# A change to a kernel

A Trainium2 kernel in Tile for eight cores. Each change is traced through the code before it is run; then its result is given, and at the end why.

## The inputs

From the reference program:

~~~python
kernel_name = 'mk_flamingo_gated_d1_seqx_r8_45d129'
~~~

The reference program's inputs, by name, type and shape, before any split over the cores:

~~~text
x: bfloat16 [2, 256, 256]
ctx_512: bfloat16 [2, 512, 64]
g_xattn: bfloat16 [1]
g_ffn: bfloat16 [1]
L0_xattn_Wq: bfloat16 [2048, 256]
L0_xattn_w_kc_q: bfloat16 [16, 128, 192]
L0_xattn_w_kc_kv: bfloat16 [16, 128, 64]
L0_xattn_W_qr: bfloat16 [16, 192, 64]
L0_xattn_W_kr: bfloat16 [16, 64, 64]
L0_xattn_Wo: bfloat16 [256, 2048]
L0_ffn_gate_w: bfloat16 [64, 256]
L0_ffn_gu_w: bfloat16 [64, 128, 256]
L0_ffn_dp_w: bfloat16 [64, 256, 64]
L0_ffn_sh_gate_w: bfloat16 [64, 256]
L0_ffn_sh_up_w: bfloat16 [64, 256]
L0_ffn_sh_down_w: bfloat16 [256, 64]
L0_ffn_sh_gate1_w: bfloat16 [1, 256]
~~~

## The kernel

This version passes the check below.

~~~python
import numpy as np
from concourse import mybir
from concourse.masks import make_identity
AF = mybir.ActivationFunctionType
ALU = mybir.AluOpType
AX = mybir.AxisListType
BF = mybir.dt.bfloat16
F32 = mybir.dt.float32
ALL = ("core_a", "core_b", "hbm")
def input_shard_spec():
    return {
        "x": ("core_a", ("core_b", "hbm"), None),
        "ctx_512": ("core_a", None, None),
        "L0_xattn_Wq": (ALL, None),
        "L0_xattn_w_kc_q": (ALL, None, None),
        "L0_xattn_w_kc_kv": (ALL, None, None),
        "L0_xattn_W_qr": (ALL, None, None),
        "L0_xattn_W_kr": (ALL, None, None),
        "L0_xattn_Wo": (None, ALL),
        "L0_ffn_gu_w": (ALL, None, None),
        "L0_ffn_dp_w": (ALL, None, None),
    }
def rope_table():
    d = np.arange(0, 64, 2, dtype=np.float32)
    inv = 1.0 / 10000.0 ** (d / 64)
    t = np.arange(512, dtype=np.float32)
    fr = t[:, None] * inv[None, :].astype(np.float32)
    sin, cos = np.sin(fr), np.cos(fr)
    sin[:, :16] *= -1.0
    tab = np.stack([cos.reshape(128, 4, 32), sin.reshape(128, 4, 32)], axis=1)
    return np.ascontiguousarray(tab.astype(np.float32)).reshape(128, 256)
ENG = mybir.EngineType
def kernel(tc, ins, outs):
    nc = tc.nc
    tab_d = nc.inline_tensor(rope_table(), name="rope_tab")
    with tc.sbuf_pool(name="sb", bufs=1) as sb, tc.psum_pool(name="ps", bufs=1) as ps:
        with tc.manual_schedule(engines={ENG.PE, ENG.DVE, ENG.Activation, ENG.Pool, ENG.SP}):
            body(tc, nc, ins, outs[0], tab_d, sb, ps)
def body(tc, nc, ins, out, tab_d, sb, ps):
    V, A, G, T = nc.vector, nc.scalar, nc.gpsimd, nc.tensor
    mm = T.matmul
    def S(shape, dt, name):
        return sb.tile(shape, dt, name=name)
    cnt = [0]
    def P(bank, shape=(128, 512), dt=F32):
        cnt[0] += 1
        return ps.tile(list(shape), dt, tag=f"b{bank}", bufs=1, name=f"p{bank}_{cnt[0]}")
    x_own = S([64, 260], BF, "x_own")
    ctx = S([128, 4, 64], BF, "ctx")
    tab = S([128, 2, 4, 32], F32, "tab")
    wq = S([128, 2, 256], BF, "wq")
    wkq = S([128, 2, 192], BF, "wkq")
    wkv = S([128, 2, 64], BF, "wkv")
    wqr = S([96, 2, 2, 64], BF, "wqr")
    wkr = S([64, 2, 64], BF, "wkr")
    wo = S([128, 2, 256], BF, "wo")
    s1 = S([128, 256], BF, "s1")
    s2 = S([65, 256], BF, "s2")
    shd = S([128, 2, 64], BF, "shd")
    guw = S([128, 8, 256], BF, "guw")
    dpw = S([128, 2, 8, 64], BF, "dpw")
    gx = S([128, 2], BF, "gx")
    D1, D2 = nc.sync.dma_start, nc.scalar.dma_start
    A.preload_act_table_set("natural_log_exp_and_others")
    D1(out=x_own[:, 0:256], in_=ins["x"][0])
    D2(out=wqr[:], in_=ins["L0_xattn_W_qr"][:].rearrange("h (c p) r -> p h c r", c=2))
    D1(out=wkr[:], in_=ins["L0_xattn_W_kr"][:].rearrange("h d r -> d h r"))
    D2(out=wkq[:], in_=ins["L0_xattn_w_kc_q"][:].rearrange("h k q -> k h q"))
    D1(out=wq[:], in_=ins["L0_xattn_Wq"][:].rearrange("(h k) d -> k h d", h=2))
    D2(out=ctx[:], in_=ins["ctx_512"][0].rearrange("(p j) d -> p j d", j=4))
    D1(out=tab[:].rearrange("p a j d -> p (a j d)"), in_=tab_d[:])
    D1(out=wo[:], in_=ins["L0_xattn_Wo"][:].rearrange("(c n) k -> n c k", c=2))
    D1(out=gx[:, 0:1], in_=ins["g_xattn"][:].unsqueeze(0).to_broadcast([128, 1]))
    D1(out=gx[:, 1:2], in_=ins["g_ffn"][:].unsqueeze(0).to_broadcast([128, 1]))
    for k in range(2):
        D1(out=guw[:, 4 * k:4 * k + 4], in_=ins["L0_ffn_gu_w"][4 * k:4 * k + 4].rearrange("e i d -> i e d"))
    D1(out=wkv[:], in_=ins["L0_xattn_w_kc_kv"][:].rearrange("h k d -> k h d"))
    D1(out=s1[0:64, :], in_=ins["L0_ffn_gate_w"][:])
    D1(out=s1[64:128, :], in_=ins["L0_ffn_sh_gate_w"][:])
    D1(out=s2[0:64, :], in_=ins["L0_ffn_sh_up_w"][:])
    D1(out=s2[64:65, :], in_=ins["L0_ffn_sh_gate1_w"][:])
    D1(out=shd[:], in_=ins["L0_ffn_sh_down_w"][:].rearrange("(c p) i -> p c i", c=2))
    for c in range(2):
        D1(out=dpw[:, c], in_=ins["L0_ffn_dp_w"][:, 128 * c:128 * c + 128, :].rearrange("e p i -> p e i"))
    ident = S([128, 128], BF, "ident")
    ident2 = S([128, 64], BF, "ident2")
    ones = S([128, 128], BF, "ones")
    sel = S([128, 4, 128], BF, "sel")
    selt = S([128, 4, 64], BF, "selt")
    i16 = S([128, 16], BF, "i16")
    eps = S([128, 1], F32, "eps")
    wtr = S([128, 8, 64], BF, "wtr")
    q0 = S([128, 8, 64], BF, "q0")
    q1 = S([128, 8, 64], BF, "q1")
    ka0 = S([128, 4, 128], BF, "ka0")
    ka1 = S([128, 4, 128], BF, "ka1")
    kv = S([128, 4, 132], BF, "kv")
    dum = S([128, 512], BF, "dum")
    xnT_all = S([128, 8, 2, 64], BF, "xnT_all")
    o_all = S([128, 8, 260], BF, "o_all")
    xn1T_all = S([128, 8, 2, 64], BF, "xn1T_all")
    rec = S([128, 4, 256], BF, "rec")
    fin_all = S([64, 8, 256], BF, "fin_all")
    V.memset(dum[:], 0.0)
    V.memset(eps[:], 1e-5)
    V.memset(x_own[:, 256:260], 0.0)
    make_identity(nc, ident[:])
    def dummy(n, cols=512, bank=7):
        pd = P(bank)
        for _ in range(n):
            mm(pd[:, 0:cols], dum[:, 0:128], dum[:, 0:cols], start=True, stop=True)
    with tc.collective(
        replica_groups=[list(range(8))],
        shared_outs=[xnT_all[:], o_all[:], xn1T_all[:], rec[:], fin_all[:], q0[0:64], q1[64:128], wtr[0:8]],
        sems=10,
    ) as cc:
        sems = cc.sems
        bc = cc.remote_dma_broadcast_einops
        G.memset(ka0[64:128], 1.0)
        G.memset(ka1[0:64], 1.0)
        G.memset(kv[:, :, 128:129], 1.0)
        G.memset(ones[:], 1.0 / 256)
        G.memset(wtr[:], 0.0)
        dummy(7)
        st = S([64, 6], F32, "st")
        ag = S([64, 2], F32, "ag")
        lv = S([64, 2], F32, "lv")
        V.bn_stats(st[:], x_own[:, 0:256])
        V.bn_aggr(ag[:], st[:])
        A.activation(lv[:, 0:1], ag[:, 1:2], AF.Ln, bias=eps[0:64])
        A.activation(lv[:, 1:2], lv[:, 0:1], AF.Exp, scale=-0.5)
        xc = S([64, 256], BF, "xc")
        V.tensor_scalar(xc[:], x_own[:, 0:256], ag[:, 0:1], None, op0=ALU.subtract)
        dg = S([64, 64], BF, "dg")
        V.tensor_scalar(dg[:], ident[0:64, 0:64], lv[:, 1:2], None, op0=ALU.mult)
        wT = S([64, 512], BF, "wT")
        pw = P(2, (64, 512), BF)
        for h in range(2):
            for c in range(2):
                T.transpose(pw[:, 192 * h + 96 * c:192 * h + 96 * c + 96], wqr[:, h, c, :], ident[0:96, 0:96])
        for h in range(2):
            T.transpose(pw[:, 384 + 64 * h:448 + 64 * h], wkr[:, h, :], ident[0:64, 0:64])
        pt = P(6, (128, 2, 64))
        for c in range(2):
            mm(pt[:, c], xc[:, 128 * c:128 * c + 128], dg[:], start=True, stop=True)
        xT = S([128, 2, 64], BF, "xT")
        A.copy(wT[:], pw[:])
        V.tensor_copy(xT[:], pt[:])
        bc(xnT_all[:], xT[:], remote_sem=sems[0], repeat="R p c t -> S p R c t")
        r1 = S([128, 4, 64], F32, "r1")
        r2 = S([128, 4, 64], F32, "r2")
        def pairs(ap):
            return ap.rearrange("p j (a b) -> p j a b", b=2)
        def dup(ap, n):
            return ap.unsqueeze(3).to_broadcast([128, 4, n, 2])
        G.tensor_tensor(pairs(r1[:]), pairs(ctx[:]), dup(tab[:, 0], 32), op=ALU.mult)
        G.tensor_tensor(i16[:], ident[:, 0:16], ident[:, 16:32], op=ALU.add)
        for k in range(2, 8):
            G.tensor_tensor(i16[:], i16[:], ident[:, 16 * k:16 * k + 16], op=ALU.add)
        G.memset(selt[:], 0.0)
        for t in range(4):
            G.tensor_copy(selt[:, t, 16 * t:16 * t + 16], i16[:])
        t1 = S([96, 2, 2, 256], BF, "t1")
        p1 = [P(0, (96, 2, 256)), P(1, (96, 2, 256))]
        for h in range(2):
            for c in range(2):
                mm(p1[h][:, c], wkq[:, h, 96 * c:96 * c + 96], wq[:, h, :], start=True, stop=True)
        p2 = P(3, (96, 2, 2, 64))
        for h in range(2):
            for c in range(2):
                mm(p2[:, h, c], wT[:, 192 * h + 96 * c:192 * h + 96 * c + 96], wT[:, 384 + 64 * h:448 + 64 * h], start=True, stop=True)
        bcw = S([96, 2, 2, 64], BF, "bcw")
        A.copy(t1[:, 0], p1[0][:])
        V.tensor_copy(t1[:, 1], p1[1][:])
        A.copy(bcw[:], p2[:])
        V.tensor_tensor(pairs(r2[:, :, 0:32]), pairs(ctx[:, :, 32:64]), dup(tab[:, 1, :, 0:16], 16), op=ALU.mult)
        V.tensor_tensor(pairs(r2[:, :, 32:64]), pairs(ctx[:, :, 0:32]), dup(tab[:, 1, :, 16:32], 16), op=ALU.mult)
        p3 = [P(4, (128, 2, 64)), P(5, (128, 2, 64))]
        mh = S([128, 2, 128], BF, "mh")
        for c in range(2):
            for h in range(2):
                for k in range(2):
                    mm(p3[c][:, h], t1[:, h, k, 128 * c:128 * c + 128], bcw[:, h, k, :], start=(k == 0), stop=(k == 1))
        A.copy(mh[:, 0].rearrange("p (h k) -> p h k", h=2), p3[0][:])
        V.tensor_copy(mh[:, 1].rearrange("p (h k) -> p h k", h=2), p3[1][:])
        V.tensor_tensor(kv[:, :, 0:64], r1[:], r2[:], op=ALU.add)
        V.tensor_copy(kv[:, :, 64:128], kv[:, :, 0:64])
        cc.wait_inc(sems[0], 16, acquire=[xnT_all[:]])
        pqs = [P(0, (128, 4, 64)), P(1, (128, 4, 64))]
        for k in range(2):
            for c in range(2):
                mm(pqs[k][:], mh[:, c, :], xnT_all[:, 4 * k:4 * k + 4, c, :], start=(c == 0), stop=(c == 1))
        qs = S([128, 8, 64], BF, "qs")
        V.tensor_copy(qs[:, 0:4], pqs[0][:])
        A.copy(qs[:, 4:8], pqs[1][:])
        bc(q0[0:64], qs[0:64], remote_sem=sems[1], rearrange="R p S t -> S p R t")
        bc(q1[64:128], qs[64:128], remote_sem=sems[2], rearrange="R p S t -> S p R t")
        G.tensor_tensor(ident2[:], ident[:, 0:64], ident[:, 64:128], op=ALU.add)
        pkv = P(2, (128, 4, 128), BF)
        for j in range(4):
            T.transpose(pkv[:, j], kv[:, j, 0:128], ident[:])
        V.tensor_copy(ka0[0:64], pkv[0:64])
        A.copy(ka1[64:128], pkv[64:128])
        ga = S([128, 12], F32, "ga")
        tg = S([128, 2], F32, "tg")
        A.activation(ga[:, 0:2], gx[:], AF.Abs)
        A.activation(ga[:, 2:4], ga[:, 0:2], AF.Exp, scale=-2.0)
        A.activation(ga[:, 4:6], gx[:], AF.Sign)
        A.activation(ga[:, 6:8], ga[:, 2:4], AF.Ln, bias=1.0)
        A.activation(ga[:, 8:10], ga[:, 6:8], AF.Exp, scale=-1.0)
        G.tensor_tensor(ga[:, 10:12], ga[:, 2:4], ga[:, 4:6], op=ALU.mult)
        G.tensor_tensor(ga[:, 10:12], ga[:, 4:6], ga[:, 10:12], op=ALU.subtract)
        G.tensor_tensor(tg[:], ga[:, 10:12], ga[:, 8:10], op=ALU.mult)
        po = P(3, (128, 2, 2, 128), BF)
        pm = P(6, (128, 2))
        for h in range(2):
            for c in range(2):
                T.transpose(po[:, h, c], wo[:, c, 128 * h:128 * h + 128], ident[:])
            for c in range(2):
                mm(pm[:, h:h + 1], wo[:, c, 128 * h:128 * h + 128], ones[:, 0:1], start=(c == 0), stop=(c == 1))
        woT = S([128, 2, 260], BF, "woT")
        wom = S([128, 2], F32, "wom")
        V.tensor_copy(wom[:], pm[:])
        V.tensor_copy(woT[:, :, 256:257], wom[:].unsqueeze(2))
        for h in range(2):
            V.tensor_scalar(woT[:, h, 0:256], po[:, h].rearrange("p c n -> p (c n)"), wom[:, h:h + 1], None, op0=ALU.subtract)
        guT = S([128, 4, 2, 2, 128], BF, "guT")
        dT = S([128, 4, 2, 128], BF, "dT")
        ws = S([128, 2, 193], BF, "ws")
        shdT = S([64, 2, 128], BF, "shdT")
        def prep_gu(p, bank, eng):
            pw = P(bank, (128, 2, 2, 128), BF)
            for e in range(2):
                for c in range(2):
                    T.transpose(pw[:, e, c], guw[:, 2 * p + e, 128 * c:128 * c + 128], ident[:])
            eng(guT[:, p].rearrange("p c g (e i) -> p e (c g) i", e=2), pw[:].rearrange("p e c (g i) -> p e (c g) i", g=2))
        def prep_d(c, bank, eng):
            pw = P(bank, (128, 4, 128), BF)
            for p in range(4):
                T.transpose(pw[:, p], dpw[:, c, 2 * p:2 * p + 2, :].rearrange("p e i -> p (e i)"), ident[:])
            eng(dT[:, :, c, :], pw[:])
        def prep_s(bank, eng):
            pw = P(bank, (128, 1024), BF)
            for c in range(2):
                T.transpose(pw[:, 256 * c:256 * c + 128], s1[:, 128 * c:128 * c + 128], ident[:])
                T.transpose(pw[:, 256 * c + 128:256 * c + 193], s2[:, 128 * c:128 * c + 128], ident[0:65, 0:65])
                T.transpose(pw[0:64, 512 + 128 * c:640 + 128 * c], shd[:, c, :], ident[:])
            eng(ws[:], pw[:, 0:512].rearrange("p (c n) -> p c n", c=2)[:, :, 0:193])
            eng(shdT[:].rearrange("p c n -> p (c n)"), pw[0:64, 512:768])
        prep_gu(0, 5, A.copy)
        cc.wait_inc(sems[1], 16, acquire=[q0[0:64]])
        cc.wait_inc(sems[2], 16, acquire=[q1[64:128]])
        nm = S([128, 8], F32, "nm")
        ctxn = S([128, 4, 2, 64], BF, "ctxn")
        ctxT = S([128, 4, 128], BF, "ctxT")
        ex = S([128, 4, 2, 4, 128], BF, "ex")
        def scores(r):
            pa = P(r % 3)
            mm(pa[64:128], q0[0:64, r, :], ka0[0:64].rearrange("p j l -> p (j l)"), start=True, stop=True)
            mm(pa[0:64], q1[64:128, r, :], ka1[64:128].rearrange("p j l -> p (j l)"), start=True, stop=True)
            V.tensor_reduce(nm[:, r:r + 1], pa[:], axis=AX.X, op=ALU.max, negate=True)
        def diag(g):
            rs = slice(2 * g, 2 * g + 2)
            V.tensor_tensor(q0[64:128, rs], ident2[64:128].unsqueeze(1).to_broadcast([64, 2, 64]),
                            nm[64:128, rs].unsqueeze(2).to_broadcast([64, 2, 64]), op=ALU.mult)
            G.tensor_tensor(q1[0:64, rs], ident2[0:64].unsqueeze(1).to_broadcast([64, 2, 64]),
                            nm[0:64, rs].unsqueeze(2).to_broadcast([64, 2, 64]), op=ALU.mult)
        def expo(g):
            for h, (q, ka) in enumerate(((q0, ka0), (q1, ka1))):
                pb = P(3 + h, (128, 4, 128))
                for j in range(4):
                    mm(pb[:, j], ka[:, j, :], q[:, 2 * g:2 * g + 2, :].rearrange("p r t -> p (r t)"), start=True, stop=True)
                A.activation(ex[:, g, h], pb[:], AF.Exp)
        pcs = {}
        pc5 = []
        def pv(g):
            if g == 0:
                pc5.append(P(5, (128, 3, 2, 65)))
            pc = pc5[0][:, g] if g < 3 else P(0, (128, 2, 65))[:]
            pcs[g] = pc
            for h in range(2):
                for j in range(4):
                    mm(pc[:, h], ex[:, g, h, j, :], kv[:, j, 64:129], start=(j == 0), stop=(j == 3))
        def norm(g):
            pc = pcs[g]
            ri = S([128, 2], F32, f"ri{g}")
            V.reciprocal(ri[:], pc[:, :, 64])
            V.tensor_tensor(ctxn[:, g], pc[:, :, 0:64], ri[:].unsqueeze(2).to_broadcast([128, 2, 64]), op=ALU.mult)
        def oproj(g, bank):
            pct = P(bank, (128, 128), BF)
            T.transpose(pct[:], ctxn[:, g].rearrange("p h d -> p (h d)"), ident[:])
            V.tensor_copy(ctxT[:, g], pct[:])
        def cols(r):
            return ctxT[:, r // 2, 64 * (r % 2):64 * (r % 2) + 64]
        def oproj2(g):
            for r in (2 * g, 2 * g + 1):
                for c in range(2):
                    mm(pxT[:, c], o_all[:, r, 128 * c:128 * c + 128], cols(r), start=False, stop=(r == 7 and c == 1))
        def resid(g):
            for r in (2 * g, 2 * g + 1):
                mm(px[:], cols(r), o_all[:, r, 0:257], start=False, stop=(r == 7))
        scores(0)
        scores(1)
        po2 = P(4, (128, 257))
        for h in range(2):
            mm(po2[64 * h:64 * h + 64, :], wkv[:, h, :], woT[:, h, 0:257], start=True, stop=True)
        osb = S([128, 260], BF, "osb")
        G.memset(osb[:, 256:260], 0.0)
        A.activation(osb[:, 0:257], po2[:], AF.Copy, scale=tg[:, 0:1])
        bc(o_all[:], osb[:], remote_sem=sems[3], repeat="R p f -> S p R f")
        diag(0)
        scores(2)
        prep_s(7, A.copy)
        scores(3)
        prep_gu(1, 6, A.copy)
        scores(4)
        expo(0)
        diag(1)
        pxT = P(7, (128, 2, 64))
        for c in range(2):
            mm(pxT[:, c], xc[:, 128 * c:128 * c + 128], ident[0:64, 0:64], start=(c == 0), stop=False)
        scores(5)
        scores(6)
        expo(1)
        diag(2)
        scores(7)
        pv(0)
        expo(2)
        diag(3)
        pv(1)
        norm(0)
        norm(1)
        cc.wait_inc(sems[3], 16, acquire=[o_all[:]])
        oproj(0, 6)
        oproj(1, 6)
        expo(3)
        px = P(2, (64, 257))
        mm(px[:], ident[0:64, 0:64], x_own[:, 0:257], start=True, stop=False)
        oproj2(0)
        oproj2(1)
        pv(2)
        norm(2)
        oproj(2, 6)
        resid(0)
        oproj2(2)
        pv(3)
        norm(3)
        resid(1)
        oproj(3, 6)
        resid(2)
        oproj2(3)
        G.memset(sel[:], 0.0)
        for p in range(4):
            G.tensor_copy(
                sel[0:8, p, :].rearrange("p (e i) -> p e i", e=2),
                ident[0:8, 2 * p:2 * p + 2].unsqueeze(2).to_broadcast([8, 2, 64]),
            )
        sq = S([128, 2, 64], BF, "sq")
        A.activation(sq[:], pxT[:], AF.Square)
        prep_gu(2, 3, V.tensor_copy)
        pvr = P(5, (128, 64))
        for c in range(2):
            mm(pvr[:], ones[:], sq[:, c], start=(c == 0), stop=(c == 1))
        resid(3)
        lv2 = S([128, 2, 64], F32, "lv2")
        A.activation(lv2[:, 0], pvr[:], AF.Ln, bias=eps[:])
        A.activation(lv2[:, 1], lv2[:, 0], AF.Exp, scale=-0.5)
        xn1T = S([128, 2, 64], BF, "xn1T")
        V.tensor_tensor(xn1T[:], pxT[:], lv2[:, 1].unsqueeze(1).to_broadcast([128, 2, 64]), op=ALU.mult)
        bc(xn1T_all[:], xn1T[:], remote_sem=sems[4], repeat="R p c t -> S p R c t")
        pr = P(5, (64, 193))
        for c in range(2):
            mm(pr[:], xn1T[:, c, :], ws[:, c, :], start=(c == 0), stop=(c == 1))
        nmx = S([64, 1], F32, "nmx")
        V.tensor_reduce(nmx[:], pr[:, 0:64], axis=AX.X, op=ALU.max, negate=True)
        le = S([64, 64], F32, "le")
        A.activation(le[:], pr[:, 0:64], AF.Exp, bias=nmx[:])
        A.preload_act_table_set("silu_and_others")
        t8 = S([64, 8], F32, "t8")
        V.max(t8[:], pr[:, 0:64])
        wu = S([64, 64], F32, "wu")
        wsum = S([64, 2], F32, "wsum")
        V.scalar_tensor_tensor(wu[:], pr[:, 0:64], t8[:, 7:8], le[:], op0=ALU.is_ge, op1=ALU.mult, accum_out=wsum[:, 0:1])
        prep_gu(3, 4, V.tensor_copy)
        V.reciprocal(wsum[:, 1:2], wsum[:, 0:1])
        wn = S([64, 64], BF, "wn")
        V.tensor_scalar(wn[:], wu[:], wsum[:, 1:2], tg[0:64, 1:2], op0=ALU.mult, op1=ALU.mult)
        pwt = P(3, (64, 64), BF)
        T.transpose(pwt[:], wn[:], ident[0:64, 0:64])
        wts = S([64, 64], BF, "wts")
        V.tensor_copy(wts[:], pwt[:])
        bc(wtr[0:8], wts[:], remote_sem=sems[5], rearrange="R (S e) t -> S e R t", sizes={"S": 8})
        xm = S([64, 1], F32, "xm")
        x1 = S([64, 256], F32, "x1")
        V.tensor_copy(xm[:], px[:, 256:257])
        prep_d(0, 0, V.tensor_copy)
        V.tensor_scalar(x1[:], px[:, 0:256], xm[:], None, op0=ALU.add)
        prep_d(1, 1, V.tensor_copy)
        cc.wait_inc(sems[4], 16, acquire=[xn1T_all[:]])
        xv = xn1T_all[:].rearrange("p r c (t i) -> p c t r i", t=4)
        wv = wtr[:].rearrange("p r (t i) -> p t r i", t=4)
        its, iws, sgs, pds = {}, {}, {}, {}
        part = S([128, 4, 256], BF, "part")
        def gate(f, p):
            pg = P(p % 2, (128, 2, 8, 16))
            for c in range(2):
                mm(pg[:], guT[:, p, c, 0, :], xv[:, c, 2 * f:2 * f + 2], start=(c == 0), stop=(c == 1))
            sgs[p] = S([128, 256], BF, f"sg{f}{p}")
            A.activation(sgs[p][:], pg[:].rearrange("p t r i -> p (t r i)"), AF.Silu)
        def up(f, p):
            pu = P(2 + p % 2, (128, 2, 8, 16))
            for c in range(2):
                mm(pu[:], guT[:, p, c, 1, :], xv[:, c, 2 * f:2 * f + 2], start=(c == 0), stop=(c == 1))
            its[p] = S([128, 256], BF, f"it{f}{p}")
            V.tensor_tensor(its[p][:], pu[:].rearrange("p t r i -> p (t r i)"), sgs[p][:], op=ALU.mult)
        def wgt(f, p):
            pwb = P(4, (128, 2, 8, 16))
            mm(pwb[:], sel[:, p, :], wv[:, 2 * f:2 * f + 2], start=True, stop=True)
            wb = S([128, 256], BF, f"wb{f}{p}")
            A.copy(wb[:], pwb[:].rearrange("p t r i -> p (t r i)"))
            iws[p] = S([128, 256], BF, f"iw{f}{p}")
            V.tensor_tensor(iws[p][:], its[p][:], wb[:], op=ALU.mult)
        def down(f, p):
            if p == 0:
                pds[f] = P(6 + f, (128, 2, 256))
            for t in range(2):
                mm(pds[f][:, t], iws[p][:, 128 * t:128 * t + 128], dT[:, p].rearrange("p c n -> p (c n)"),
                   start=(p == 0 and t == 0), stop=(p == 3 and t == 1))
        def send(f):
            V.tensor_copy(part[:, 2 * f:2 * f + 1], pds[f][:, 0:1])
            A.copy(part[:, 2 * f + 1:2 * f + 2], pds[f][:, 1:2])
            bc(rec[:, 2 * f:2 * f + 2], part[:, 2 * f:2 * f + 2], remote_sem=sems[6 + f],
               rearrange="R (S i) t f -> S (R i) t f", sizes={"S": 8})
        gate(0, 0)
        up(0, 0)
        gate(0, 1)
        up(0, 1)
        gate(0, 2)
        up(0, 2)
        cc.wait_inc(sems[5], 16, acquire=[wtr[0:8]])
        wgt(0, 0)
        gate(0, 3)
        up(0, 3)
        wgt(0, 1)
        wgt(0, 2)
        down(0, 0)
        wgt(0, 3)
        down(0, 1)
        gate(1, 0)
        up(1, 0)
        down(0, 2)
        gate(1, 1)
        up(1, 1)
        down(0, 3)
        wgt(1, 0)
        gate(1, 2)
        send(0)
        up(1, 2)
        wgt(1, 1)
        gate(1, 3)
        up(1, 3)
        down(1, 0)
        wgt(1, 2)
        down(1, 1)
        wgt(1, 3)
        shs = S([64, 64], BF, "shs")
        A.activation(shs[:], pr[:, 64:128], AF.Silu)
        sm = S([64, 3], F32, "sm")
        A.activation(sm[:, 0:1], pr[:, 192:193], AF.Tanh, scale=0.5)
        shi = S([64, 64], BF, "shi")
        V.tensor_tensor(shi[:], pr[:, 128:192], shs[:], op=ALU.mult)
        down(1, 2)
        psi = P(0, (64, 64), BF)
        T.transpose(psi[:], shi[:], ident[0:64, 0:64])
        shiT = S([64, 64], BF, "shiT")
        V.tensor_copy(shiT[:], psi[:])
        down(1, 3)
        psh = P(1, (64, 256))
        mm(psh[:], shiT[:], shdT[:].rearrange("p c n -> p (c n)"), start=True, stop=True)
        send(1)
        V.tensor_scalar(sm[:, 1:2], sm[:, 0:1], 0.5, 0.5, op0=ALU.mult, op1=ALU.add)
        V.tensor_scalar(sm[:, 2:3], sm[:, 1:2], tg[0:64, 1:2], None, op0=ALU.mult)
        base = S([64, 256], F32, "base")
        V.scalar_tensor_tensor(base[:], psh[:], sm[:, 2:3], x1[:], op0=ALU.mult, op1=ALU.add)
        fin = S([64, 256], BF, "fin")
        for f in range(2):
            pf = P(2 + f, (64, 256))
            cc.wait_inc(sems[6 + f], 16, acquire=[rec[:, 2 * f:2 * f + 2]])
            rows = slice(32 * f, 32 * f + 32)
            for t in range(2):
                mm(pf[rows], selt[:, 2 * f + t, rows], rec[:, 2 * f + t, :], start=(t == 0), stop=(t == 1))
            V.tensor_tensor(fin[rows], pf[rows], base[rows], op=ALU.add)
            bc(fin_all[rows], fin[rows], remote_sem=sems[8 + f], repeat="R p f -> S p R f")
        for f in range(2):
            cc.wait_inc(sems[8 + f], 16, acquire=[fin_all[32 * f:32 * f + 32]])
    ov = out[:, :, :].rearrange("b (r t) d -> t (b r) d", t=64)
    nc.scalar.dma_start(out=ov[0:32], in_=fin_all[0:32])
    nc.sync.dma_start(out=ov[32:64], in_=fin_all[32:64])
~~~

## The check

Each version is built for the chip and then run in the instruction-level simulator with its race detector on. The run must end, and the outputs must be finite and agree with the reference within bounds. A version can fail by a data race, a semaphore race, a deadlock, NaN or inf, wrong values, a read of memory that it has not written, or a refusal by the build. The simulator fills memory that was never written with NaN and refuses most reads of bytes that still belong to an earlier tile. Tile gives a tile its slot at its first write; tiles of one tag take their slots in the order in which the code first writes them, while other ready work may be reordered; a deadlock over slots is found when the kernel is built. The race detector takes semaphore waits and drains, with what follows from them, as order. Queue order serves between TensorE's matmuls and transposes, except in the row-tile case below; on another engine it does not order a compute instruction's write after an earlier compute instruction's read, whatever the distance. It also counts as data races, when nothing orders them, two engines on one PSUM bank and 32-partition quadrant, reads included; two matmuls from different row tiles of one tiling mode into one bank and quadrant; and two Pool instructions in which different Q7 cores both read or both write the same 16 partitions, the cores being counted from each operand's start partition. A wait on an engine's compute instruction covers its earlier compute instructions. Most reads of SBUF or PSUM bytes last written under another tensor's name are refused, padding included.

## Change 1, to the kernel above

~~~diff
--- before.py
+++ after.py
@@ -310,44 +310,43 @@
         bc(o_all[:], osb[:], remote_sem=sems[3], repeat="R p f -> S p R f")
         diag(0)
         scores(2)
-        prep_s(7, A.copy)
+        prep_gu(1, 6, A.copy)
         scores(3)
-        prep_gu(1, 6, A.copy)
+        diag(1)
         scores(4)
         expo(0)
-        diag(1)
+        scores(5)
+        diag(2)
+        prep_s(7, A.copy)
+        scores(6)
+        expo(1)
         pxT = P(7, (128, 2, 64))
         for c in range(2):
             mm(pxT[:, c], xc[:, 128 * c:128 * c + 128], ident[0:64, 0:64], start=(c == 0), stop=False)
-        scores(5)
-        scores(6)
-        expo(1)
-        diag(2)
         scores(7)
+        diag(3)
         pv(0)
         expo(2)
-        diag(3)
+        norm(0)
         pv(1)
-        norm(0)
         norm(1)
-        cc.wait_inc(sems[3], 16, acquire=[o_all[:]])
+        expo(3)
         oproj(0, 6)
         oproj(1, 6)
-        expo(3)
         px = P(2, (64, 257))
         mm(px[:], ident[0:64, 0:64], x_own[:, 0:257], start=True, stop=False)
+        cc.wait_inc(sems[3], 16, acquire=[o_all[:]])
+        pv(2)
+        norm(2)
         oproj2(0)
         oproj2(1)
-        pv(2)
-        norm(2)
         oproj(2, 6)
-        resid(0)
-        oproj2(2)
         pv(3)
         norm(3)
+        oproj2(2)
+        resid(0)
+        oproj(3, 6)
         resid(1)
-        oproj(3, 6)
-        resid(2)
         oproj2(3)
         G.memset(sel[:], 0.0)
         for p in range(4):
@@ -361,16 +360,23 @@
         pvr = P(5, (128, 64))
         for c in range(2):
             mm(pvr[:], ones[:], sq[:, c], start=(c == 0), stop=(c == 1))
-        resid(3)
         lv2 = S([128, 2, 64], F32, "lv2")
         A.activation(lv2[:, 0], pvr[:], AF.Ln, bias=eps[:])
         A.activation(lv2[:, 1], lv2[:, 0], AF.Exp, scale=-0.5)
+        resid(2)
+        resid(3)
+        prep_d(0, 0, V.tensor_copy)
+        prep_d(1, 1, V.tensor_copy)
+        prep_gu(3, 4, A.copy)
         xn1T = S([128, 2, 64], BF, "xn1T")
         V.tensor_tensor(xn1T[:], pxT[:], lv2[:, 1].unsqueeze(1).to_broadcast([128, 2, 64]), op=ALU.mult)
         bc(xn1T_all[:], xn1T[:], remote_sem=sems[4], repeat="R p c t -> S p R c t")
-        pr = P(5, (64, 193))
+        pr = P(7, (64, 193))
         for c in range(2):
             mm(pr[:], xn1T[:, c, :], ws[:, c, :], start=(c == 0), stop=(c == 1))
+        xm = S([64, 1], F32, "xm")
+        x1 = S([64, 256], F32, "x1")
+        V.tensor_copy(xm[:], px[:, 256:257])
         nmx = S([64, 1], F32, "nmx")
         V.tensor_reduce(nmx[:], pr[:, 0:64], axis=AX.X, op=ALU.max, negate=True)
         le = S([64, 64], F32, "le")
@@ -381,21 +387,10 @@
         wu = S([64, 64], F32, "wu")
         wsum = S([64, 2], F32, "wsum")
         V.scalar_tensor_tensor(wu[:], pr[:, 0:64], t8[:, 7:8], le[:], op0=ALU.is_ge, op1=ALU.mult, accum_out=wsum[:, 0:1])
-        prep_gu(3, 4, V.tensor_copy)
         V.reciprocal(wsum[:, 1:2], wsum[:, 0:1])
         wn = S([64, 64], BF, "wn")
         V.tensor_scalar(wn[:], wu[:], wsum[:, 1:2], tg[0:64, 1:2], op0=ALU.mult, op1=ALU.mult)
-        pwt = P(3, (64, 64), BF)
-        T.transpose(pwt[:], wn[:], ident[0:64, 0:64])
-        wts = S([64, 64], BF, "wts")
-        V.tensor_copy(wts[:], pwt[:])
-        bc(wtr[0:8], wts[:], remote_sem=sems[5], rearrange="R (S e) t -> S e R t", sizes={"S": 8})
-        xm = S([64, 1], F32, "xm")
-        x1 = S([64, 256], F32, "x1")
-        V.tensor_copy(xm[:], px[:, 256:257])
-        prep_d(0, 0, V.tensor_copy)
-        V.tensor_scalar(x1[:], px[:, 0:256], xm[:], None, op0=ALU.add)
-        prep_d(1, 1, V.tensor_copy)
+        dummy(4, 512, 5)
         cc.wait_inc(sems[4], 16, acquire=[xn1T_all[:]])
         xv = xn1T_all[:].rearrange("p r c (t i) -> p c t r i", t=4)
         wv = wtr[:].rearrange("p r (t i) -> p t r i", t=4)
@@ -414,7 +409,7 @@
             its[p] = S([128, 256], BF, f"it{f}{p}")
             V.tensor_tensor(its[p][:], pu[:].rearrange("p t r i -> p (t r i)"), sgs[p][:], op=ALU.mult)
         def wgt(f, p):
-            pwb = P(4, (128, 2, 8, 16))
+            pwb = P(4 + p % 2, (128, 2, 8, 16))
             mm(pwb[:], sel[:, p, :], wv[:, 2 * f:2 * f + 2], start=True, stop=True)
             wb = S([128, 256], BF, f"wb{f}{p}")
             A.copy(wb[:], pwb[:].rearrange("p t r i -> p (t r i)"))
@@ -422,23 +417,56 @@
             V.tensor_tensor(iws[p][:], its[p][:], wb[:], op=ALU.mult)
         def down(f, p):
             if p == 0:
-                pds[f] = P(6 + f, (128, 2, 256))
+                if f == 0:
+                    both = P(6, (128, 2, 256))
+                    pds[f] = [both[:, 0], both[:, 1], both]
+                else:
+                    pds[f] = [P(7, (128, 256))[:], P(6, (128, 256))[:]]
             for t in range(2):
-                mm(pds[f][:, t], iws[p][:, 128 * t:128 * t + 128], dT[:, p].rearrange("p c n -> p (c n)"),
-                   start=(p == 0 and t == 0), stop=(p == 3 and t == 1))
+                mm(pds[f][t], iws[p][:, 128 * t:128 * t + 128], dT[:, p].rearrange("p c n -> p (c n)"),
+                   start=(p == 0 and (f == 1 or t == 0)), stop=(p == 3 and (f == 1 or t == 1)))
         def send(f):
-            V.tensor_copy(part[:, 2 * f:2 * f + 1], pds[f][:, 0:1])
-            A.copy(part[:, 2 * f + 1:2 * f + 2], pds[f][:, 1:2])
+            if f == 0:
+                A.copy(part[:, 0:2], pds[0][2][:])
+            else:
+                V.tensor_copy(part[:, 2], pds[1][0])
+                A.copy(part[:, 3], pds[1][1])
             bc(rec[:, 2 * f:2 * f + 2], part[:, 2 * f:2 * f + 2], remote_sem=sems[6 + f],
                rearrange="R (S i) t f -> S (R i) t f", sizes={"S": 8})
+        def combine(f):
+            pf = P(5 - f, (64, 256))
+            cc.wait_inc(sems[6 + f], 16, acquire=[rec[:, 2 * f:2 * f + 2]])
+            rows = slice(32 * f, 32 * f + 32)
+            for t in range(2):
+                mm(pf[rows], selt[:, 2 * f + t, rows], rec[:, 2 * f + t, :], start=(t == 0), stop=(t == 1))
+            V.tensor_tensor(fin[rows], pf[rows], base[rows], op=ALU.add)
+            bc(fin_all[rows], fin[rows], remote_sem=sems[8 + f], repeat="R p f -> S p R f")
         gate(0, 0)
         up(0, 0)
+        pwt = P(5, (64, 64), BF)
+        T.transpose(pwt[:], wn[:], ident[0:64, 0:64])
+        wts = S([64, 64], BF, "wts")
+        V.tensor_copy(wts[:], pwt[:])
+        bc(wtr[0:8], wts[:], remote_sem=sems[5], rearrange="R (S e) t -> S e R t", sizes={"S": 8})
+        shs = S([64, 64], BF, "shs")
+        sm = S([64, 3], F32, "sm")
+        A.activation(shs[:], pr[:, 64:128], AF.Silu)
+        A.activation(sm[:, 0:1], pr[:, 192:193], AF.Tanh, scale=0.5)
+        shi = S([64, 64], BF, "shi")
+        V.tensor_tensor(shi[:], pr[:, 128:192], shs[:], op=ALU.mult)
         gate(0, 1)
         up(0, 1)
+        psi = P(5, (64, 64), BF)
+        T.transpose(psi[:], shi[:], ident[0:64, 0:64])
+        shiT = S([64, 64], BF, "shiT")
+        V.tensor_copy(shiT[:], psi[:])
         gate(0, 2)
         up(0, 2)
         cc.wait_inc(sems[5], 16, acquire=[wtr[0:8]])
         wgt(0, 0)
+        psh = P(7, (64, 256))
+        mm(psh[:], shiT[:], shdT[:].rearrange("p c n -> p (c n)"), start=True, stop=True)
+        V.tensor_scalar(x1[:], px[:, 0:256], xm[:], None, op0=ALU.add)
         gate(0, 3)
         up(0, 3)
         wgt(0, 1)
@@ -446,15 +474,19 @@
         down(0, 0)
         wgt(0, 3)
         down(0, 1)
+        V.tensor_scalar(sm[:, 1:2], sm[:, 0:1], 0.5, 0.5, op0=ALU.mult, op1=ALU.add)
+        V.tensor_scalar(sm[:, 2:3], sm[:, 1:2], tg[0:64, 1:2], None, op0=ALU.mult)
+        base = S([64, 256], F32, "base")
+        V.scalar_tensor_tensor(base[:], psh[:], sm[:, 2:3], x1[:], op0=ALU.mult, op1=ALU.add)
         gate(1, 0)
         up(1, 0)
         down(0, 2)
         gate(1, 1)
         up(1, 1)
         down(0, 3)
+        send(0)
         wgt(1, 0)
         gate(1, 2)
-        send(0)
         up(1, 2)
         wgt(1, 1)
         gate(1, 3)
@@ -463,34 +495,12 @@
         wgt(1, 2)
         down(1, 1)
         wgt(1, 3)
-        shs = S([64, 64], BF, "shs")
-        A.activation(shs[:], pr[:, 64:128], AF.Silu)
-        sm = S([64, 3], F32, "sm")
-        A.activation(sm[:, 0:1], pr[:, 192:193], AF.Tanh, scale=0.5)
-        shi = S([64, 64], BF, "shi")
-        V.tensor_tensor(shi[:], pr[:, 128:192], shs[:], op=ALU.mult)
         down(1, 2)
-        psi = P(0, (64, 64), BF)
-        T.transpose(psi[:], shi[:], ident[0:64, 0:64])
-        shiT = S([64, 64], BF, "shiT")
-        V.tensor_copy(shiT[:], psi[:])
+        fin = S([64, 256], BF, "fin")
+        combine(0)
         down(1, 3)
-        psh = P(1, (64, 256))
-        mm(psh[:], shiT[:], shdT[:].rearrange("p c n -> p (c n)"), start=True, stop=True)
         send(1)
-        V.tensor_scalar(sm[:, 1:2], sm[:, 0:1], 0.5, 0.5, op0=ALU.mult, op1=ALU.add)
-        V.tensor_scalar(sm[:, 2:3], sm[:, 1:2], tg[0:64, 1:2], None, op0=ALU.mult)
-        base = S([64, 256], F32, "base")
-        V.scalar_tensor_tensor(base[:], psh[:], sm[:, 2:3], x1[:], op0=ALU.mult, op1=ALU.add)
-        fin = S([64, 256], BF, "fin")
-        for f in range(2):
-            pf = P(2 + f, (64, 256))
-            cc.wait_inc(sems[6 + f], 16, acquire=[rec[:, 2 * f:2 * f + 2]])
-            rows = slice(32 * f, 32 * f + 32)
-            for t in range(2):
-                mm(pf[rows], selt[:, 2 * f + t, rows], rec[:, 2 * f + t, :], start=(t == 0), stop=(t == 1))
-            V.tensor_tensor(fin[rows], pf[rows], base[rows], op=ALU.add)
-            bc(fin_all[rows], fin[rows], remote_sem=sems[8 + f], repeat="R p f -> S p R f")
+        combine(1)
         for f in range(2):
             cc.wait_inc(sems[8 + f], 16, acquire=[fin_all[32 * f:32 * f + 32]])
     ov = out[:, :, :].rearrange("b (r t) d -> t (b r) d", t=64)
~~~

### Trace

1. The diff, hunk by hunk.
   - Attention: reorders `prep_gu(1, 6, ...)`, `diag`, `prep_s(7, ...)`, `scores`, `norm`, `oproj`, `resid` and the wait on `sems[3]`. Banks 0 to 7, unchanged in number.
   - Norm: `resid(2)` and `resid(3)` go after `lv2`; `prep_d(0, 0)`, `prep_d(1, 1)` and `prep_gu(3, 4, A.copy)` come earlier; `pr` goes from bank 5 to 7; `xm` is read early.
   - Router: the `pwt`/`wts` block, its broadcast on `sems[5]` and `x1` leave; `dummy(4, 512, 5)` comes in.
   - FFN helpers: `wgt` alternates banks 4 and 5; `pds[1]` becomes two tiles, banks 7 and 6; `send(0)` becomes one ScalarE copy; `combine(f)` uses banks 5 and 4.
   - FFN sequence: `pwt` (bank 5), the shared expert, `psi` (5), `psh` (7), `x1` and `base` are placed among the gates; `combine(0)` precedes `down(1, 3)`.

2. Attention order. `diag(1)` reads `nm[:, 2:4]`; `scores(2)` and `scores(3)` precede it. `diag(2)` follows `scores(5)`, and `diag(3)` follows `scores(7)`. Each `expo(g)` follows its `diag(g)`. The queries for each group are complete before their matmuls.

3. Bank 7 in attention. `prep_s(7, A.copy)` reads its tile with two ScalarE copies before `pxT = P(7, ...)` is first written. `pxT` is then read by `sq` and by `xn1T`. `pr = P(7, (64, 193))` is first written after `xn1T`. Bank 7 closes up to here.

4. Bank 5 in attention. `norm(0)` now reads `pc5` between `pv(0)` and `pv(1)`, which is the same bank. Is this a collision? Both go through one tile, and Tile serializes a same-bank pair on two engines. The `start` of a `pv(1)` group clears the written-bits of the bank, but the Trainium skill's PSUM page says that data stays, and group 0 has finished accumulating. It closes.

5. The wait on `sems[3]` now sits after `px`'s first matmul and before `pv(2)`. The first reader of `o_all` is `oproj2(0)`, after the wait. The broadcast `bc(o_all[:], osb[:], ...)` precedes the wait on every core. It closes.

6. Norm region. `px` gets `resid(0..3)`; the last, `stop=(r == 7)`, comes before `V.tensor_copy(xm[:], px[:, 256:257])`. `prep_d(0, 0)` takes bank 0 after `norm(3)` read `pv(3)`'s tile there; `prep_d(1, 1)` takes bank 1 after `scores(7)`. `prep_gu(3, 4, A.copy)` takes bank 4 after `expo(3)`. These close.

7. Bank 5 later. `pvr` is read by `lv2`, then `dummy(4, 512, 5)`, `pwt`, `psi`, `wgt(0, 1)`, `wgt(0, 3)`, `wgt(1, 1)`, `wgt(1, 3)`, `combine(0)`. Each tile is evacuated before the next in code order. Bank 4: `wgt` with even `p`, then `combine(1)`. Both close.

8. Bank 7 later: the last read of `pr` is `shi`, before `psh`; `psh` is read by `base`, before `down(1, 0)` first writes `pds[1][0]`. Bank 6: `oproj(3, 6)`, then `both`, read by `send(0)` before `down(1, 0)` writes `pds[1][1]`. Both close.

9. Bank 2. `px = P(2, (64, 257))` is unchanged. Its readers now are `xm`, before the gates, and
   `V.tensor_scalar(x1[:], px[:, 0:256], xm[:], None, op0=ALU.add)`, after `wgt(0, 0)` and `psh`. What else takes tag `b2` between? `up` has `pu = P(2 + p % 2, (128, 2, 8, 16))`:
   - `up(0, 0)`: bank 2;
   - `up(0, 1)`: bank 3;
   - `up(0, 2)`: bank 2.
   Both bank 2 calls stand before the `x1` line. In the old code `x1` stood before `gate(0, 0)`.

10. Can `up(0, 0)` get a slot? The tag has `bufs=1`, so its `pu` needs `px` to be released, and the release depends on every accessor, `x1` included. `x1` is a VectorE instruction. Earlier in VectorE's code order stands `V.tensor_tensor(its[p][:], pu[:]..., sgs[p][:], op=ALU.mult)` of `up(0, 0)`, which reads that `pu`. The cycle:
    - `up(0, 0)`'s matmul waits for `px`'s release;
    - the release waits for `x1`;
    - `x1` stands behind the `its` multiply on VectorE;
    - the multiply waits for `up(0, 0)`'s matmul.

11. Could `x1` be pulled forward? Its data, `px` and `xm`, are ready, so a free scheduler could run it early. But the body runs inside `tc.manual_schedule(engines={ENG.PE, ENG.DVE, ENG.Activation, ENG.Pool, ENG.SP})`, which names VectorE and TensorE; its name and argument indicate that the written order is kept on these engines. With that order the cycle has no exit, and it is a slot cycle that the build finds. How strictly the block binds is the one point that no printed line spells out.

12. Remaining places. `pds[0]`: one bank, `start` only at `p == 0 and t == 0`, so the second half finds its bits clear and overwrites, as the PSUM page describes. `pds[1]`: two banks, each half with its own `start` at `p == 0` and `stop` at `p == 3`. `part[:, 2]` and `pds[1][0]` are both [128, 256]. No fault.

13. `combine(0)` waits on `sems[6]`, whose sends come from `send(0)` of all cores, ahead of any wait that could hold them; `rec[:, 0:2]` and `rec[:, 2:4]` keep separate semaphores. `base` is written before `combine(0)` reads it, and `fin` gets its rows 0 to 31 and 32 to 63 separately. `sems[5]`: the broadcast of `wts` still precedes its wait. No semaphore fault.

14. Weighing. The one fault is the `px` tile kept alive past `up(0, 0)`'s claim of the only slot of bank 2. It does not depend on timing under the written order, and it is met while the kernel is built, before any value exists. A pass would need the scheduler to move `x1` ahead of the `its` multiply despite the manual order. The forecast is a deadlock over slots.

Verdict before the run: it deadlocks (chance of passing: 8 in 100).

### Result

The version deadlocked.

~~~text
concourse.bass_interp.DeadlockException: Deadlock detected!
Tile p2_50_585 (needed by I-586, InstMatmult from kernel.py::408) is waiting for a slot of tag 'b2' of pool 'ps' (bufs=1); all of that tag's slots are held by p2_38_458.
If the tiles on a line above must be live at the same time, raise bufs= for their tag or give some of them another tag.
Core 0, ins I-587, InstMatmult from kernel.py::408 deadlocked waiting for instruction I-586, InstMatmult from kernel.py::408 to start in instruction I-587
Core 0, ins I-589, InstTensorTensor from kernel.py::410 deadlocked waiting for instruction I-587, InstMatmult from kernel.py::408 to complete in instruction I-589
Core 0, ins I-591, InstMatmult from kernel.py::447 deadlocked waiting for instruction I-587, InstMatmult from kernel.py::408 to start in instruction I-591
Core 0, ins I-593, InstTensorCopy from kernel.py::449 deadlocked waiting for instruction I-591, InstMatmult from kernel.py::447 to complete in instruction I-593
Core 0, ins I-593, InstTensorCopy from kernel.py::449 deadlocked waiting for instruction I-589, InstTensorTensor from kernel.py::410 to start in instruction I-593
Core 0, ins I-594, InstRemoteDMABroadcastHostgenTriggerAnt from kernel.py::450 deadlocked waiting for instruction I-593, InstTensorCopy from kernel.py::449 to complete in instruction I-594
Core 0, ins I-600, InstTensorTensor from kernel.py::456 deadlocked waiting for instruction I-593, InstTensorCopy from kernel.py::449 to start in instruction I-600
Core 0, ins I-602, InstMatmult from kernel.py::402 deadlocked waiting for instruction I-591, InstMatmult from kernel.py::447 to start in instruction I-602
Core 0, ins I-603, InstMatmult from kernel.py::402 deadlocked waiting for instruction I-602, InstMatmult from kernel.py::402 to start in instruction I-603
Core 0, ins I-605, InstActivation from kernel.py::404 deadlocked waiting for instruction I-
~~~

## Trying a fix

Step 10 found it. `p2_38_458` is `px`; `p2_50_585` is the `pu` of `up(0, 0)`. I-586 lacks the slot, and I-589 is the `its` multiply of that cycle. The repair reads `x1` before the gates: after `wn`, off the router's chain, and before `dummy(4, 512, 5)`.

~~~diff
--- before.py
+++ after.py
@@ -391,4 +391,5 @@
         wn = S([64, 64], BF, "wn")
         V.tensor_scalar(wn[:], wu[:], wsum[:, 1:2], tg[0:64, 1:2], op0=ALU.mult, op1=ALU.mult)
+        V.tensor_scalar(x1[:], px[:, 0:256], xm[:], None, op0=ALU.add)
         dummy(4, 512, 5)
         cc.wait_inc(sems[4], 16, acquire=[xn1T_all[:]])
@@ -467,5 +468,4 @@
         psh = P(7, (64, 256))
         mm(psh[:], shiT[:], shdT[:].rearrange("p c n -> p (c n)"), start=True, stop=True)
-        V.tensor_scalar(x1[:], px[:, 0:256], xm[:], None, op0=ALU.add)
         gate(0, 3)
         up(0, 3)
~~~

`x1` needs only `px`, complete after `resid(3)`, and `xm`, so it can run before the first `its` multiply and free bank 2 for `up(0, 0)`. No tile or byte is added. A second fault could hide in the later chains of banks 5, 6 and 7; recounted, each last reader precedes the next first write without depending on it. The new order of sends in `combine(0)` is the remaining, smaller risk. Chance of passing: 88 in 100.

The patched version passed the check.

The run confirms that, with `x1` read before the gates, the slot cycle is gone and the check finds no second fault; the patched version was not run on a chip. The patch cures the fault. It gives up one part of the change, `x1` among the gates. Directly after `xm` would also serve.

## Why change 1 failed

The deciding rule is one slot per tag until every accessor of its holder is done; it comes from `bufs=1` in `P` and from the message. The printed excerpt does not show the link through `x1`; that link follows from the code, and the patch, which moves that line alone, bears it out. The original kernel also has `px` and the `pu` of `up(0, 0)` in bank 2, but there `x1` stands before `gate(0, 0)`, so VectorE reaches it without needing that `pu`.

On a chip. The build stops while the instructions are being ordered, so no program exists and nothing reaches a chip.

The trace in hindsight. The forecast was right, and by the right cause: steps 9 and 10 decided it. The result settles step 11, which rested on a guess about how strictly `manual_schedule` keeps the order: `x1` was not pulled forward. Step 7 is false in "Each tile is evacuated before the next in code order": `dummy(4, 512, 5)` writes a bank 5 tile that nothing reads, so it is only written and then released; its closing for bank 5 still stands. Step 13 says too much in "ahead of any wait that could hold them": `send(0)` stands behind the waits on `sems[4]` and `sems[5]`, whose buffers feed it; those counts come from earlier sends, so its conclusion still stands. The trace named no second fault, and the patched version showed none.

To carry over. When a change moves an access of a tile past the first write of the tile that is to take its slot, check whether that access waits, by the order kept on its engine or by its data, for an instruction that needs the newer tile.
